# A change to a kernel

A Trainium2 kernel in raw Bass. Each change is traced through the code before it is run; then its result is given, and at the end why.

## The inputs

The reference program's inputs, by name, type and shape:

~~~text
x: float32 [128, 64, 256]
adj: int32 [128, 64, 64]
L0_gnn_W_proj: float32 [256, 256]
L0_gnn_W_att: float32 [8, 64]
L0_gnn_b_att: float32 [8]
L1_gnn_attn_w: float32 [3, 512]
L1_gnn_attn_b: float32 [3]
L1_gnn_W1: float32 [3, 256, 1024]
L1_gnn_b1: float32 [3, 1024]
L1_gnn_W2: float32 [3, 1024, 256]
L1_gnn_b2: float32 [3, 256]
L1_gnn_g1: float32 [3, 256]
L1_gnn_beta1: float32 [3, 256]
L1_gnn_g2: float32 [3, 256]
L1_gnn_beta2: float32 [3, 256]
~~~

## The kernel

This version passes the check below. Parts that the changes do not touch are left out, as marked.

~~~python
from contextlib import ExitStack
import concourse.bass as bass
from concourse import mybir
F32 = mybir.dt.float32
F32R = mybir.dt.float32r
I32 = mybir.dt.int32
ALU = mybir.AluOpType
ACT = mybir.ActivationFunctionType
AX = mybir.AxisListType.X
P = 128
NEG = -1e30
SLOPE = 0.2
EPS = 1e-5
def at_least(eng, sem, value):
    if not isinstance(value, int) or value > 0:
        eng.wait_ge(sem, value)
def pause(eng, sem, value, own):
    if not isinstance(value, int) or value > 0:
        eng.wait_ge(sem, value)
        eng.sem_inc(own, 1)
class Steps:
    def __init__(self, eng, sem, per):
        self.eng, self.sem, self.per, self.base, self.k = eng, sem, per, 0, 0
    def unit(self, n):
        assert self.k in (0, self.per), self.k
        self.base, self.k = n * self.per, 0
# ... lines 27 to 29 left out
    def done(self, instruction):
        self.k += 1
        instruction.then_inc(self.sem, 1)
    def wait(self):
        self.eng.wait_ge(self.sem, self.base + self.k)
def graph_net(nc, x, adj, w_proj, w_att, b_att, attn_w, attn_b, w1, b1, w2, b2, g1, beta1, g2, beta2, out):
    B, N, D = x.shape
    H, K2 = w_att.shape
    HK = K2 // 2
    L, _, F = w1.shape
    NT = B * N // P
    GPT = P // N
    KD = D // P
    CF = F // P
    TG = 4
    NG = NT // TG
    TOK = TG * P
    QG = 4
    LAPS = NG // QG
    SLOTS = L * QG
    WC = D + 2 * H
    HC = HK + 1
# ... lines 52 to 58 left out
    def row(ap, n):
        return ap.rearrange("(a n) -> a n", a=1).broadcast_to([P, n])
    ctx = ExitStack()
    with ctx:
        def sb(name, shape, dt=F32, where=None):
            return (where or ctx).enter_context(nc.sbuf_tensor(name, shape, dt))
        def sem(name):
            return ctx.enter_context(nc.semaphore(name))
        bank = [ctx.enter_context(nc.psum_tensor(f"bank{i}", [P, 512], F32)) for i in range(6)]
        heads2 = ctx.enter_context(nc.psum_tensor("bank6_7", [P, 2, 512], F32))
        bank += [heads2[:, 0, :], heads2[:, 1, :]]
        ident = sb("ident", [P, P])
        node_of = sb("node_of", [P, N])
        same_graph = sb("same_graph", [P, P])
        minus_half = sb("minus_half", [P, TG])
        w1_hi, w1_lo = (sb(n, [P, L, KD, F], F32R) for n in ("w1_hi", "w1_lo"))
        w2_hi, w2_lo = (sb(n, [P, L, CF, D], F32R) for n in ("w2_hi", "w2_lo"))
        b1_col = sb("b1_col", [P, L, CF])
        g1_col = sb("g1_col", [P, L, KD])
        g1_row = sb("g1_row", [P, L, D])
        att_row = sb("att_row", [P, L, 2, D])
        attb_row = sb("attb_row", [P, L])
        XR = QG * TG
        xin = sb("xin", [P, XR, D])
        adjin = sb("adjin", [P, XR, N], I32)
        x_cur = xin[:].rearrange("p (g t) d -> p g t d", g=QG)
        adj_raw = adjin[:].rearrange("p (g t) j -> p g t j", g=QG)
# ... lines 86 to 89 left out
        raw = sb("raw_weights", [P, L, KD * F])
        raw_end = raw[:].rearrange("p l f -> p (l f)")
        TP = TG // 2
        def in_raw(at, *shape):
# ... lines 94 to 99 left out
        mask = in_raw(0, QG, TG * N).rearrange("p g (t j) -> p g t j", t=TG)
        x_other = in_raw(1024, 2, TP * D).rearrange("p g (t d) -> p g t d", t=TP)
        diag_hi, diag_lo = (sb(n, [P, TG, N], F32R) for n in ("diag_hi", "diag_lo"))
        mask_sum = in_raw(2048, TG, N)
        scored2, leaky2, shifted2 = (in_raw(at, TG, N) for at in (2560, 2816, 3072))
# ... lines 105 to 109 left out
        ve_a, ve_f, ng_a, ng_f = (sb(n, [P, TG]) for n in ("ve_a", "ve_f", "ng_a", "ng_f"))
        rs_a, rs_f, nm_a, nm_f = (sb(n, [P, TG]) for n in ("rs_a", "rs_f", "nm_a", "nm_f"))
        first = ExitStack()
        second = ExitStack()
        with first:
            wcat = sb("wcat", [P, KD, WC], where=first)
            batt_row = sb("batt_row", [P, H], where=first)
            b1_raw = sb("b1_raw", [P, L, CF], where=first)
            beta1_col = sb("beta1_col", [P, L, KD], where=first)
            beta1_parts = sb("beta1_parts", [P, L, KD, 2], F32R, where=first)
            s_w1 = [sem(f"w1_loaded{l}") for l in range(L)]
            s_w2, s_ready = sem("w2_loaded"), sem("w2_seen")
            s_col, s_rows, s_cat, s_batt = sem("columns_loaded"), sem("rows_loaded"), sem("wcat_loaded"), sem("batt_loaded")
            s_fill, s_const, s_same = sem("consts_filled"), sem("consts_made"), sem("same_graph_made")
            s_su = sem("wcat_steps")
            s_bias, s_b1, s_beta = sem("bias_products"), sem("bias_kept"), sem("beta_parts_made")
            s_whi, s_wlo, s_w2lo = sem("weight_hi"), sem("w1_lo_made"), sem("w2_lo_made")
            W1P, W2P = KD * F // 4, L * CF * D // (NT - 16)
            hrelu = sb("hrelu", [P, 2, D], where=first)
            hT = sb("hT", [P, 2, D], where=first)
            xh = sb("xh", [P, 4, H, HC], where=first)
            xh_other = sb("xh_other", [P, 4, HP, HC], where=first)
            src_hi, src_lo = (sb(n, [P, 4, H], F32R, where=first) for n in ("src_hi", "src_lo"))
            a_dst = sb("a_dst", [P, 4, H], where=first)
            dst_diag = sb("dst_diag", [P, 2, H, N], where=first)
            no_edge = sb("no_edge", [P, 2, N], F32R, where=first)
# ... lines 136 to 145 left out
            watt_row = scratch[:, 0:2 * D].rearrange("p (i h k) -> p i h k", i=2, h=H)
            prod = scratch[:, 2 * D:3 * D].rearrange("p (h k) -> p h k", h=H)
            stats = sb("stats", [P, 2, 6], where=first)
            mv = sb("mv", [P, 4, 2, 2], where=first)
            vare, neg, rstd, nmr = (sb(n, [P, 4, 2], where=first) for n in ("vare", "neg", "rstd", "nmr"))
# ... lines 151 to 156 left out
            q_xp, q_xh, q_asd, q_diag = sem("q_proj"), sem("q_xh"), sem("q_src_dst"), sem("q_diag")
            q_bc, q_d, q_e = sem("q_masked_spread"), sem("q_shifted"), sem("q_weights")
            q_cp, q_identr, q_xs, q_own_pe = sem("q_scores_kept"), sem("q_ident_r"), sem("q_xh_other"), sem("q_tensor_paused")
# ... lines 160 to 166 stand in the diff
                    step(tau, tau)
                with eng.Fori(HEAD // 4, NT // 4) as i:
                    for t in range(4):
                        step(i * 4 + t, t)
# ... lines 171 to 173 left out
            def has(T):
                return not isinstance(T, int) or 0 <= T < NT
            def w1_parts(tau):
                return W1_PARTS.get(tau, ()) if isinstance(tau, int) else ()
            def w1_part(w, part):
                return w[:, part // 4].rearrange("p c f -> p (c f)")[:, part % 4 * W1P:(part % 4 + 1) * W1P]
            def splits_w2(tau):
                return not isinstance(tau, int)
# ... lines 182 to 187 left out
            def first_sync(sp, tail):
# ... lines 189 to 198 left out
                with nc.allow_non_contiguous_dma(reason="small columns, broadcast rows"):
                    load_group(0, 0)
                    for k in range(KD):
                        sp.dma_start(wcat[:, k, 0:D], w_proj[k * P:(k + 1) * P, :]).then_inc(s_cat, 16)
                    for i in range(2):
                        sp.dma_start(watt_row[:, i], w_att[:, i * HK:(i + 1) * HK].rearrange("(a h) k -> a h k", a=1)
                                     .broadcast_to([P, H, HK])).then_inc(s_cat, 16)
# ... lines 206 to 218 stand in the diff
                    pause(sp, q_xs, 32 * T, q_own_sp)
                    sp.dma_start(xh_other[0:N, r % 4], xh[N:P, r % 4, 0:HP]).then_inc(q_xs, 16)
                    sp.dma_start(xh_other[N:P, r % 4], xh[0:N, r % 4, HP:H]).then_inc(q_xs, 16)
                def step(tau, t, m):
                    if has(tau - 4):
                        exchange(tau - 4, t - 4)
                    if t % 4 == 3 and (not isinstance(tau, int) or 4 <= m + 2 < NG):
                        pause(sp, q_res, (m - 1) * 4, q_own_sp)
                        load_group(m + 2, (t // 4 + 2) % 4)
                    if t % 4 == 1 and (not isinstance(tau, int) or 0 <= m - 3 < NG):
# ... lines 229 to 234 stand in the diff
                for tau in range(NT - 16, NT + LAG):
                    step(tau, tau, tau // 4)
                    tail(tau)
                for g in range((NT + LAG - 2) // 4 - 2, NG):
                    store_group(g, g % 2)
            def first_tensor(pe, tail):
                def step(tau, t):
                    T, r = tau - 8, (t - 8)
                    if has(T):
# ... lines 244 to 246 left out
                        for p in range(HP):
                            for e in range(2):
                                for g in range(GPT):
                                    rows = slice(e * N, (e + 1) * N)
                                    value = xh[rows, r % 4, e * HP + p, :] if e == g else xh_other[rows, r % 4, p, :]
                                    mm = pe.matmul(heads2[g * N:(g + 1) * N, e, p * P:p * P + HC],
                                                   weights_T[rows, r % 2, p, g * N:(g + 1) * N], value, start=True, stop=True)
                        mm.then_inc(q_ag, 1)
                    T, r = tau - 2, (t - 2)
                    if has(T):
# ... lines 257 to 260 left out
                        for k in range(KD):
                            mm = pe.transpose(bank[r % 2][:, k * P:(k + 1) * P], hrelu[:, r % 2, k * P:(k + 1) * P], ident[:])
                        mm.then_inc(q_tr, 1)
                    T, r = tau - 7, (t - 7)
                    if has(T):
                        pe.wait_ge(q_e, T + 1)
                        at_least(pe, q_ev, T)
                        for p in range(HP):
                            mm = pe.transpose(bank[5][:, p * P:(p + 1) * P], weights[:, p].rearrange("p e j -> p (e j)"), ident[:])
                        mm.then_inc(q_wt, 1)
# ... lines 271 to 286 left out
                    if has(T):
                        if isinstance(T, int) and T == 0:
                            pe.wait_ge(s_su, 2 * KD * 2)
# ... lines 290 to 292 left out
                        for k in range(KD):
                            mm = pe.matmul(bank[2 + r % 2][:, 0:WC], hT[:, r % 2, k * P:(k + 1) * P], wcat[:, k, :],
                                           start=(k == 0), stop=(k == KD - 1))
                        mm.then_inc(q_xp, 1)
                steps(pe, step, tail)
            def first_scalar(act, tail):
                def step(tau, t):
# ... lines 300 to 309 left out
                    if has(T):
# ... lines 311 to 315 left out
                        act.copy(xh[:, r % 4, :, 0:HK], bank[2 + r % 2][:, 0:D].rearrange("p (h k) -> p h k", h=H)).then_inc(q_xh, 1)
# ... lines 317 to 329 left out
                    if has(T):
                        act.wait_ge(q_nmr, T + 1)
                        at_least(act, q_tr, T - 1)
                        act.activation(hrelu[:, r % 2, :], xin[:, T % XR, :], ACT.Relu,
                                       bias=nmr[:, r % 4, 0:1], scale=rstd[:, r % 4, 0:1]).then_inc(q_h, 1)
# ... lines 335 to 346 left out
                    if has(T):
# ... lines 348 to 350 left out
                        act.activation(x_act[:, T % 8, :],
                                       x_res[:, T % 8, :], ACT.Relu,
                                       bias=nmr[:, (r + 1) % 4, 1:2], scale=rstd[:, (r + 1) % 4, 1:2]).then_inc(q_act, 1)
                    if isinstance(tau, int) and tau == HEAD - 1:
                        act.wait_ge(s_w2, 16 * L)
                        act.sem_inc(s_ready, 1)
                steps(act, step, tail)
            def first_gpsimd(pool, tail):
                pool.memset(ident[:], 0.0).then_inc(s_fill, 1)
                pool.memset(node_of[:], 0.0).then_inc(s_fill, 1)
# ... lines 361 to 370 left out
                def step(tau, t):
                    if splits_w2(tau):
                        pool.wait_ge(s_whi, 4 * L + 1 + (tau - HEAD))
                        pool.tensor_tensor(w2_part(w2_lo, tau), raw_part(tau),
                                           w2_part(w2_hi, tau).bitcast(F32), ALU.subtract).then_inc(s_w2lo, 1)
# ... lines 376 to 386 left out
                    if has(T):
# ... lines 388 to 390 left out
                        pool.tensor_tensor(x_res[:, T % 8, :], headout[:], xin[:, T % XR, :], ALU.add).then_inc(q_res, 1)
                    T, r = tau - 4, (t - 4)
                    if has(T):
                        pool.wait_ge(q_asd, 3 * T + 2)
                        at_least(pool, q_bc, T - 1)
                        for hs in (slice(0, H // 2), slice(H // 2, H)):
                            pool.tensor_tensor(dst_diag[:, r % 2, hs], node_of[:].unsqueeze(1).broadcast_to([P, H // 2, N]),
                                               a_dst[:, r % 4, hs].unsqueeze(2).broadcast_to([P, H // 2, N]),
                                               ALU.mult).then_inc(q_diag, 1)
                    if counted(tau):
                        pool.wait_ge(q_rs, tau + 1)
                        pool.tensor_tensor(nmr[:, t % 4, :], neg[:, t % 4, :], rstd[:, t % 4, :], ALU.mult).then_inc(q_nmr, 1)
                steps(pool, step, tail)
            def first_vector(dve, tail):
                dve.memset(same_graph[:], 0.0).then_inc(s_same, 1)
# ... lines 406 to 430 stand in the diff
                        dve.tensor_scalar(no_edge[:, r % 2], adjin[:, T % XR, :], 0.0, NEG, ALU.is_le, ALU.mult).then_inc(q_ne, 1)
                    if has(tau):
                        if t % 4 == 0:
                            pause(dve, q_ld, 32 * (tau // 4 + 1), q_own)
                        dve.bn_stats(stats[:, 0, :], xin[:, tau % XR, :]).then_inc(q_s0, 1)
                    if isinstance(tau, int) and tau == HEAD - 1:
                        dve.wait_ge(s_col, 48)
                        dve.tensor_copy(beta1_parts[:, :, :, 0], beta1_col[:]).then_inc(s_beta, 1)
                        dve.wait_ge(s_beta, 1)
                        dve.tensor_tensor(beta1_parts[:, :, :, 1], beta1_col[:], beta1_parts[:, :, :, 0].bitcast(F32),
                                          ALU.subtract).then_inc(s_beta, 1)
                    scores = tau - 6
                    if has(scores):
                        score.unit(scores)
                        dve.wait_ge(q_cp, scores + 1)
# ... lines 446 to 451 left out
                    if has(scores):
                        score.wait()
# ... lines 454 to 463 left out
                    if has(T):
                        dve.wait_ge(q_xh, T + 1)
                        at_least(dve, q_bc, T - 3)
                        dve.tensor_copy(src_hi[:, r % 4, :], bank[2 + r % 2][:, D:D + H]).then_inc(q_asd, 1)
# ... lines 468 to 473 left out
                    if counted(tau):
                        dve.wait_ge(q_mean, tau + 1)
                        dve.tensor_scalar(neg[:, t % 4].unsqueeze(2), mv[:, t % 4, :, 0:1], -1.0, None, ALU.mult)
                        dve.tensor_scalar(vare[:, t % 4].unsqueeze(2), mv[:, t % 4, :, 1:2], EPS, None, ALU.add).then_inc(q_mv, 1)
                    if has(scores):
                        score.wait()
# ... lines 480 to 483 left out
                    if has(T):
                        heads.wait()
# ... lines 486 to 490 left out
                    if has(T):
# ... lines 492 to 494 left out
                        X = bank[2 + r % 2]
                        dve.tensor_tensor(a_dst[:, r % 4, :], X[:, D + H:D + 2 * H], batt_row[:], ALU.add).then_inc(q_asd, 1)
# ... lines 497 to 505 left out
        with second:
            nT_hi, nT_lo = (sb(n, [P, 2, KD, TOK], F32R, where=second) for n in ("nT_hi", "nT_lo"))
# ... lines 508 to 512 left out
            HID, FF = (bank[0], bank[1], bank[4]), (bank[2], bank[3])
            SPREAD = ATT_T = bank[5]
            AGG = NT_B = (bank[6], bank[7])
            BEHIND = 2
            s_in = [sem(f"group_loaded{g}") for g in range(QG)]
# ... lines 518 to 526 left out
            s_spread, s_sc, s_sh, s_at = sem("dst_spread"), sem("score_steps"), sem("shifted_ready"), sem("attn_ready")
            s_atT, s_atk, s_agg = sem("attn_T_ready"), sem("attn_T_kept"), sem("aggregated")
            s_inv, s_u, s_sta, s_mva = sem("row_sums"), sem("residual_a"), sem("a_stats"), sem("a_mean_var")
            s_rsa, s_nma, s_n = sem("a_rstd"), sem("a_shift"), sem("n_ready")
            s_nT, s_nhi, s_nlo, s_base = sem("nT"), sem("nT_hi_ready"), sem("nT_lo_ready"), sem("base_ready")
            s_b, s_g2, s_c1 = sem("bias_rows_loaded"), sem("g2_rows_loaded"), sem("c1_row_made")
            b2_row = y_tok[:, 0, 0:L, :]
# ... lines 534 to 540 stand in the diff
            def first_part_over(eng):
                eng.wait_ge(q_act, NT)
                eng.wait_ge(q_nmr, NT + 9)
                eng.wait_ge(q_vh, 2 * NT)
                eng.wait_ge(q_ag, NT)
                eng.wait_ge(q_st, 32 * NG)
            def layer_group(s):
                return s % SLOTS // QG, s % QG
            def ahead(s, last):
                return [not last or s + n < SLOTS for n in (1, 2, 3)]
            def second_sync(sp):
                def load(lap, g):
                    n = lap * QG + g
                    sp.dma_start(x_cur[:, g], act_d[:, bass.ts(n, TG), :]).then_inc(s_in[g], 16)
                    sp.dma_start(adj_raw[:, g], adj_v[:, bass.ts(n, TG), :]).then_inc(s_in[g], 16)
# ... lines 556 to 558 left out
                def tail(tau):
                    g, at = divmod(tau - (NT - 3), 4)
# ... lines 561 to 563 left out
                    if tau == NT + 4:
                        sp.wait_ge(s_w2lo, NT - HEAD)
                        exchange(0, 0)
                        exchange(0, 1)
                def before():
                    first_part_over(sp)
                    with nc.allow_non_contiguous_dma(reason="broadcast rows"):
                        for dst, src, done in ((c1_row[:], beta1, s_b), (b2_row, b2, s_b),
                                               (g2_row[:], g2, s_g2), (beta2_row[:], beta2, s_g2)):
                            sp.dma_start(dst.rearrange("p l d -> p (l d)"),
                                         row(src.rearrange("l d -> (l d)"), L * D)).then_inc(done, 16)
# ... lines 575 to 588 left out
                def exchange(i, s):
                    l, g = layer_group(s)
                    V = i * SLOTS + s
# ... lines 592 to 599 left out
                def some(i, which, last):
                    for s in which:
                        nxt, nxt2, nxt3 = ahead(s, last)
# ... lines 603 to 614 left out
            def second_tensor(pe):
# ... lines 616 to 622 left out
                def turn_attn(V, s):
                    pe.wait_ge(s_at, V + 1)
                    for t in range(TP):
                        mm = pe.transpose(ATT_T[:, t * P:(t + 1) * P], attn[:, t].rearrange("p e j -> p (e j)"), ident[:])
                    mm.then_inc(s_atT, 1)
                def aggregate(V, s):
# ... lines 629 to 631 left out
                    for t in range(TP):
                        for e in range(2):
                            for g in range(GPT):
                                rows = slice(e * N, (e + 1) * N)
                                value = x_cur[rows, q, e * TP + t, :] if e == g else x_other[rows, s % 2, t, :]
                                mm = pe.matmul(AGG[e][g * N:(g + 1) * N, t * D:(t + 1) * D],
                                               attn_T[rows, t, g * N:(g + 1) * N], value, start=True, stop=True)
                    mm.then_inc(s_agg, 1)
                def turn_n(V, s):
                    for k in range(KD):
                        if k == 0:
                            pe.wait_ge(s_n, TG * (V + 1))
                        for t in range(TG):
                            mm = pe.transpose(NT_B[k][:, t * P:(t + 1) * P], n_tok[:, s % 2, t, k * P:(k + 1) * P], ident[:])
                        mm.then_inc(s_nT, 1)
                def hidden(U, s, c):
                    l, g = layer_group(s)
                    if c == 0:
                        pe.wait_ge(s_nlo, KD * (U + 1))
                    at_least(pe, s_split, CF * U + c - 2)
                    for k in range(KD):
                        for p, (w, a) in enumerate(((w1_hi, nT_hi), (w1_hi, nT_lo), (w1_lo, nT_hi))):
                            mm = pe.matmul(HID[(CF * s + c) % 3][:], w[:, l, k, c * P:(c + 1) * P], a[:, s % 2, k, :],
                                           start=(k == 0 and p == 0), stop=(k == KD - 1 and p == 2))
                    mm.then_inc(s_hid, 1)
                def output(U, s, c):
                    l, g = layer_group(s)
                    r = (CF * s + c) % HRING
                    pe.wait_ge(s_split, CF * U + c + 1)
                    if c == 0:
                        at_least(pe, s_y, TG * U)
                    for t in range(TG):
                        for p, (a, w) in enumerate(((hid_hi, w2_hi), (hid_hi, w2_lo), (hid_lo, w2_hi))):
                            mm = pe.matmul(FF[t // 2][:, (t % 2) * D:(t % 2 + 1) * D], a[:, r, t * P:(t + 1) * P],
# ... lines 666 to 703 stand in the diff
                    for done, count in ((q_hT, NT), (q_xh, NT), (q_asd, 3 * NT), (q_vs, 2 * NT), (q_cp, NT), (s_b1, 2)):
                        pe.wait_ge(done, count)
                def some(i, which, last):
                    for s in which:
                        U = i * SLOTS + s
                        nxt, nxt2, nxt3 = ahead(s, last)
                        for c in range(CF):
# ... lines 711 to 721 stand in the diff
                        for c in range(CF - BEHIND, CF):
                            output(U, s, c)
                first_tensor(pe, tail)
                slots(pe, before, some, lambda U: None)
            def second_scalar(act):
                def gelu(U, s, c):
                    l, g = layer_group(s)
                    h = HID[(CF * s + c) % 3]
                    act.wait_ge(s_hid, CF * U + c + 1)
                    act.activation(h[:], h[:], ACT.Gelu, bias=b1_col[:, l, c:c + 1]).then_inc(s_gelu, 1)
                def high(U, s, c):
                    act.wait_ge(s_gelu, CF * U + c + 1)
                    at_least(act, s_ff, CF * U + c + 1 - HRING)
                    act.copy(hid_hi[:, (CF * s + c) % HRING, :], HID[(CF * s + c) % 3][:]).then_inc(s_hi, 1)
# ... lines 736 to 740 left out
                def exp(V, s):
                    act.wait_ge(s_sh, V + 1)
                    at_least(act, s_atT, V)
                    act.activation(attn.rearrange("p t e j -> p e t j"),
                                   shifted2.rearrange("p (e t) j -> p e t j", e=2), ACT.Exp).then_inc(s_at, 1)
# ... lines 746 to 749 left out
                def norm_n(V, s):
                    act.wait_ge(s_nma, V + 1)
                    for t in range(TG):
                        act.activation(n_tok[:, s % 2, t, :], n_tok[:, s % 2, t, :], ACT.Identity, bias=nm_a[:, t:t + 1],
                                       scale=rs_a[:, t:t + 1]).then_inc(s_n, 1)
                def split_n(V, s):
                    l, g = layer_group(s)
                    for k in range(KD):
                        act.wait_ge(s_nT, KD * V + k + 1)
                        act.activation(nT_hi[:, s % 2, k, :], NT_B[k][:], ACT.Copy, scale=g1_col[:, l, k:k + 1]).then_inc(s_nhi, 1)
                def tail(tau):
                    if tau == NT + 7:
                        exp(0, 0)
                    if tau == NT + 8:
                        keep_attn(0, 0)
# ... lines 765 to 783 stand in the diff
                                norm_n(U + 1, s + 1)
                            if nxt and c == 5:
                                split_n(U + 1, s + 1)
                        if nxt2:
                            exp(U + 2, s + 2)
                def after(U):
                    norm_y(U, (SLOTS - 1) % 2, range(TG))
                first_scalar(act, tail)
                slots(act, before, some, after)
            def second_gpsimd(pool):
                pool.sem_inc(s_fin, 4)
                pool.sem_inc(s_x, 8)
                HALF = (slice(0, TG // 2), slice(TG // 2, TG))
                def post(i, s):
# ... lines 798 to 802 left out
                    for h in HALF:
                        pool.tensor_tensor(xg[:, h], y[:, h], g2_row[:, l].unsqueeze(1).broadcast_to([P, TG // 2, D]),
                                           ALU.mult).then_inc(s_x, 1)
                    for n, h in enumerate(HALF):
                        pool.wait_ge(s_x, 4 * U + 9 + n)
                        pool.tensor_tensor(xg[:, h], xg[:, h], beta2_row[:, l].unsqueeze(1).broadcast_to([P, TG // 2, D]),
                                           ALU.add).then_inc(s_x, 1)
                def finish(i, s):
                    l, g = layer_group(s)
                    U = i * SLOTS + s
                    if s % SLOTS // QG == L - 1:
                        pool.wait_ge(s_res[g % 2], 16 * (i * (QG // 2) + g // 2 + 1))
                        for n, h in enumerate(HALF):
                            pool.wait_ge(s_x, 4 * U + 11 + n)
                            pool.tensor_tensor(x_fin[:, g % 2, h], x_fin[:, g % 2, h], y_tok[:, s % 2, h],
                                               ALU.add).then_inc(s_fin, 1)
                def make_base(V, s):
                    l, g = layer_group(s)
                    pool.wait_ge(s_n, TG * (V + 1))
                    pool.wait_ge(s_nT, KD * (V + 1))
                    base = n_tok[:, s % 2]
                    for h in HALF:
                        pool.tensor_tensor(base[:, h], base[:, h], g1_row[:, l].unsqueeze(1).broadcast_to([P, TG // 2, D]),
                                           ALU.mult).then_inc(s_base, 1)
                    for n, h in enumerate(HALF):
                        pool.wait_ge(s_base, 4 * V + 1 + n)
                        pool.tensor_tensor(base[:, h], base[:, h], c1_row[:, l].unsqueeze(1).broadcast_to([P, TG // 2, D]),
                                           ALU.add).then_inc(s_base, 1)
                def scale_n(V):
# ... lines 832 to 835 left out
                    pool.tensor_tensor(nm_a[:], ng_a[:], rs_a[:], ALU.mult).then_inc(s_nma, 1)
                def scale_y(U):
# ... lines 838 to 840 left out
                    pool.wait_ge(s_rsf, U + 1)
                    pool.tensor_tensor(nm_f[:], ng_f[:], rs_f[:], ALU.mult).then_inc(s_nmf, 1)
                def before():
# ... lines 844 to 850 stand in the diff
                def some(i, which, last):
                    for s in which:
                        U = i * SLOTS + s
                        nxt, nxt2, nxt3 = ahead(s, last)
# ... lines 855 to 859 left out
                        if nxt:
# ... lines 861 to 870 left out
            def second_vector(dve):
                score = Steps(dve, s_sc, 9)
                def low(U, s, c):
                    r = (CF * s + c) % HRING
                    dve.wait_ge(s_hi, CF * U + c + 1)
                    dve.tensor_tensor(hid_lo[:, r, :], HID[(CF * s + c) % 3][:], hid_hi[:, r, :].bitcast(F32),
                                      ALU.subtract).then_inc(s_split, 1)
                def take_y(i, s):
                    U = i * SLOTS + s
                    dve.wait_ge(s_ff, CF * (U + 1))
                    dve.wait_ge(s_base, 4 * U + 4)
                    dve.wait_ge(s_x, 4 * U + 4)
                    if 0 <= s - 2 - (L - 1) * QG:
                        dve.wait_ge(s_fin, 2 * (i * QG + s + 1 - (L - 1) * QG))
                    elif s < 2:
                        dve.wait_ge(s_fin, 2 * (i * QG + s + 1))
                    for t in range(TG):
                        dve.tensor_tensor(y_tok[:, s % 2, t, :], FF[t // 2][:, (t % 2) * D:(t % 2 + 1) * D], n_tok[:, s % 2, t, :],
                                          ALU.add).then_inc(s_y, 1)
# ... lines 890 to 893 left out
                def spread_y(U):
# ... lines 895 to 899 left out
                    dve.tensor_scalar(ng_f[:].unsqueeze(2), mv_f[:, :, 0:1], -1.0, None, ALU.mult)
                    dve.tensor_scalar(ve_f[:].unsqueeze(2), mv_f[:, :, 1:2], EPS, None, ALU.add).then_inc(s_vef, 1)
                def dots_of(i, s, ts):
                    l, g = layer_group(s)
                    V = i * SLOTS + s
                    if ts[0] == 0:
                        if l == 0:
                            dve.wait_ge(s_in[g], 32 * (i + s // SLOTS + 1))
                        else:
                            dve.wait_ge(s_x, 4 * (V - QG) + 12)
                    for t in ts:
                        for j, dst in enumerate((s_src, s_dst)):
                            n = 2 * t + j
# ... lines 913 to 925 stand in the diff
                    dve.tensor_tensor(diag_hi[:], node_of[:].unsqueeze(1).broadcast_to([P, TG, N]),
                                      dst_hi[:].bitcast(F32).unsqueeze(2).broadcast_to([P, TG, N]), ALU.mult).then_inc(s_dg, 1)
# ... lines 928 to 942 stand in the diff
                    score.resume(V, 3)
                    score.wait()
                    dve.wait_ge(s_spread, V + 1)
                    for t in range(TG):
                        score.done(dve.scalar_tensor_tensor(scored2[:, t, :], SPREAD[:, t * N:(t + 1) * N], src_b[:, t:t + 1],
                                                            mask[:, g, t, :], ALU.add, ALU.add))
                    score.wait()
                    score.done(dve.scalar_tensor_tensor(leaky2, scored2, SLOPE, scored2, ALU.mult, ALU.max))
                    score.wait()
                    score.done(dve.tensor_reduce(top2[:], leaky2, AX, ALU.max))
                    score.wait()
                    at_least(dve, s_at, V)
                    dve.tensor_tensor(shifted2, leaky2, top2[:].unsqueeze(2).broadcast_to([P, TG, N]),
                                      ALU.subtract).then_inc(s_sh, 1)
                def row_sums(V):
                    dve.wait_ge(s_at, V + 1)
                    dve.tensor_reduce(row_sum[:].rearrange("p (e t) -> p e t", e=2), attn.rearrange("p t e j -> p e t j"),
                                      AX, ALU.add).then_inc(s_inv, 1)
# ... lines 961 to 963 left out
                def residual(i, s):
                    l, g = layer_group(s)
                    V = i * SLOTS + s
                    dve.wait_ge(s_agg, V + 1)
                    dve.wait_ge(s_inv, 2 * V + 2)
                    for t in range(TG):
                        dve.scalar_tensor_tensor(n_tok[:, s % 2, t, :], AGG[t // 2][:, (t % 2) * D:(t % 2 + 1) * D],
                                                 row_inv[:, t:t + 1], x_cur[:, g, t, :], ALU.mult, ALU.add).then_inc(s_u, 1)
# ... lines 972 to 975 left out
                def spread_n(V):
# ... lines 977 to 981 left out
                    dve.tensor_scalar(ng_a[:].unsqueeze(2), mv_a[:, :, 0:1], -1.0, None, ALU.mult)
                    dve.tensor_scalar(ve_a[:].unsqueeze(2), mv_a[:, :, 1:2], EPS, None, ALU.add).then_inc(s_vea, 1)
                def split_n(V, s):
                    l, g = layer_group(s)
                    for k in range(KD):
                        dve.wait_ge(s_nhi, KD * V + k + 1)
                        dve.scalar_tensor_tensor(nT_lo[:, s % 2, k, :], NT_B[k][:], g1_col[:, l, k:k + 1],
                                                 nT_hi[:, s % 2, k, :].bitcast(F32), ALU.mult, ALU.subtract).then_inc(s_nlo, 1)
# ... lines 990 to 997 stand in the diff
                        dots_of(0, 0, range(2, 4))
                        diagonal(0, 0)
# ... lines 1000 to 1005 stand in the diff
                        row_invs(0)
                        residual(0, 0)
                        stats_n(0, 0)
                        spread_n(0)
                    if tau == NT + 9:
# ... lines 1011 to 1016 stand in the diff
                    dve.wait_ge(s_b1, 1)
                    dve.tensor_tensor(b1_col[:], products[:, :, :, 1], b1_col[:], ALU.add).then_inc(s_b1, 1)
# ... lines 1019 to 1026 stand in the diff
                        nxt, nxt2, nxt3 = ahead(s, last)
                        if s > 0:
                            take_y(i, s - 1)
                        if nxt:
                            row_sums(U + 1)
                        if s > 0:
                            stats_y(U - 1, s - 1)
                        if nxt:
                            row_invs(U + 1)
                        if s > 0:
# ... lines 1037 to 1052 stand in the diff
                        low(U, s, 6)
                        if nxt3:
                            dots_of(i, s + 3, range(0, 2))
                        low(U, s, 7)
                        if nxt3:
                            dots_of(i, s + 3, range(2, 4))
                            diagonal(i, s + 3)
                def after(U):
                    take_y(LAPS - 1, SLOTS - 1)
                    stats_y(U, SLOTS - 1)
# ... lines 1063 to 1102 left out
~~~

## The check

Each version is built for the chip and then run in the instruction-level simulator with its race detector on. The run must end, and the outputs must be finite and agree with the reference within bounds. A version can fail by a data race, a semaphore race, a deadlock, NaN or inf, wrong values, a read of memory that it has not written, or a refusal by the build. The simulator fills memory that was never written with NaN and refuses most reads of bytes that still belong to an earlier tile.

## Change 1, to the kernel above

~~~diff
--- before.py
+++ after.py
@@ -160,7 +160,7 @@
             q_wt, q_ev, q_ag = sem("q_weights_T"), sem("q_weights_T_kept"), sem("q_heads")
             q_res, q_mean, q_act = sem("q_res"), sem("q_mean"), sem("q_act")
             HEAD, LAG = 16, 10
-            W1_PARTS = {5: (0, 1), 6: (2, 3), 7: (4, 5), 8: (6, 7), 9: (8,), 10: (9,), 11: (10,), 12: (11,)}
+            W1_PARTS = {6: (0, 1), 7: (2, 3), 8: (4, 5), 9: (6, 7), 10: (8, 9), 11: (10,), 12: (11,)}
             assert W2P * (NT - HEAD) == L * CF * D
             def steps(eng, step, tail):
                 for tau in range(HEAD):
@@ -206,13 +206,19 @@
                     sp.dma_start(batt_row[:], row(b_att, H)).then_inc(s_batt, 16)
                     for g in range(1, 4):
                         load_group(g, g)
-                    for col, src, n in ((beta1_col, beta1, KD), (g1_col, g1, KD), (b1_raw, b1, CF)):
-                        sp.dma_start(col[:], src.rearrange("l (c p) -> p l c", p=P)).then_inc(s_col, 16)
-                    sp.dma_start(g1_row[:].rearrange("p l d -> p (l d)"),
-                                 row(g1.rearrange("l d -> (l d)"), L * D)).then_inc(s_rows, 16)
-                    sp.dma_start(att_row[:].rearrange("p l a d -> p (l a d)"),
-                                 row(attn_w.rearrange("l d -> (l d)"), L * 2 * D)).then_inc(s_rows, 16)
-                    sp.dma_start(attb_row[:], row(attn_b, L)).then_inc(s_rows, 16)
+                def constants(tau):
+                    with nc.allow_non_contiguous_dma(reason="small columns, broadcast rows"):
+                        for at, col, src, n in ((6, beta1_col, beta1, KD), (7, g1_col, g1, KD), (8, b1_raw, b1, CF)):
+                            if tau == at:
+                                sp.dma_start(col[:], src.rearrange("l (c p) -> p l c", p=P)).then_inc(s_col, 16)
+                        if tau == 9:
+                            sp.dma_start(g1_row[:].rearrange("p l d -> p (l d)"),
+                                         row(g1.rearrange("l d -> (l d)"), L * D)).then_inc(s_rows, 16)
+                        if tau == 10:
+                            sp.dma_start(att_row[:].rearrange("p l a d -> p (l a d)"),
+                                         row(attn_w.rearrange("l d -> (l d)"), L * 2 * D)).then_inc(s_rows, 16)
+                        if tau == 12:
+                            sp.dma_start(attb_row[:], row(attn_b, L)).then_inc(s_rows, 16)
                 def exchange(T, r):
                     pause(sp, q_xh, T + 1, q_own_sp)
                     pause(sp, q_ag, T - 3, q_own_sp)
@@ -229,6 +235,7 @@
                         store_group(m - 3, (t // 4 - 3) % 2)
                 for tau in range(16):
                     step(tau, tau, tau // 4)
+                    constants(tau)
                 with sp.Fori(1, NT // 16 - 1) as i:
                     for t in range(16):
                         step(i * 16 + t, t, i * 4 + t // 4)
@@ -406,25 +413,28 @@
                 dve.wait_ge(s_same, 1)
                 for g in range(GPT):
                     dve.memset(same_graph[g * N:(g + 1) * N, g * N:(g + 1) * N], 1.0).then_inc(s_same, 1)
-                dve.wait_ge(s_cat, 16 * (KD + 2))
-                done = 0
-                for k in range(KD):
-                    for i in range(2):
-                        if done:
-                            dve.wait_ge(s_su, done)
-                        dve.tensor_tensor(prod[:], wcat[:, k, 0:D].rearrange("p (h k) -> p h k", h=H), watt_row[:, i],
-                                          ALU.mult).then_inc(s_su, 1)
-                        dve.wait_ge(s_su, done + 1)
-                        dve.tensor_reduce(wcat[:, k, D + i * H:D + (i + 1) * H], prod[:], AX, ALU.add).then_inc(s_su, 1)
-                        done += 2
                 dve.memset(xh[:, :, :, HK:HC], 1.0).then_inc(q_zero, 1)
                 dve.memset(mv[:], 0.0).then_inc(q_zero, 1)
                 dve.wait_ge(q_zero, 2)
                 dve.wait_ge(s_const, 3)
                 dve.tensor_copy(ident_r[:], ident[:]).then_inc(q_identr, 1)
+                def att_columns():
+                    dve.wait_ge(s_cat, 16 * (KD + 2))
+                    done = 0
+                    for k in range(KD):
+                        for i in range(2):
+                            if done:
+                                dve.wait_ge(s_su, done)
+                            dve.tensor_tensor(prod[:], wcat[:, k, 0:D].rearrange("p (h k) -> p h k", h=H), watt_row[:, i],
+                                              ALU.mult).then_inc(s_su, 1)
+                            dve.wait_ge(s_su, done + 1)
+                            dve.tensor_reduce(wcat[:, k, D + i * H:D + (i + 1) * H], prod[:], AX, ALU.add).then_inc(s_su, 1)
+                            done += 2
                 score = Steps(dve, q_vs, 2)
                 heads = Steps(dve, q_vh, 2)
                 def step(tau, t):
+                    if isinstance(tau, int) and tau == 2:
+                        att_columns()
                     T, r = tau - 4, (t - 4)
                     if has(T):
                         at_least(dve, q_bc, T - 1)
@@ -534,7 +544,7 @@
             def slots(eng, before, some, after):
                 before()
                 some(0, range(2), False)
-                with eng.Fori(0, LAPS - 1) as i:
+                for i in range(LAPS - 1):
                     some(i, range(2, SLOTS + 2), False)
                 some(LAPS - 1, range(2, SLOTS), True)
                 after((LAPS - 1) * SLOTS + SLOTS - 1)
@@ -666,38 +676,40 @@
                                            w[:, l, c, :], start=(c == 0 and t % 2 == 0 and p == 0),
                                            stop=(c == CF - 1 and p == 2), skip_group_check=True)
                     mm.then_inc(s_ff, 1)
-                def bias(l):
+                def bias(l, cs):
                     if l == 0:
                         pe.wait_ge(q_hT, NT)
                         pe.wait_ge(s_beta, 2)
                         pe.wait_ge(s_whi, 4 * L)
                         pe.wait_ge(s_wlo, 4 * L)
-                    for c in range(CF):
+                    for c in cs:
                         at = 2 * (l * CF + c)
                         for k in range(KD):
                             for w in (w1_hi, w1_lo):
                                 mm = pe.matmul(bank[0][:, at:at + 2], w[:, l, k, c * P:(c + 1) * P], beta1_parts[:, l, k, :],
                                                start=(c == 0 and k == 0 and w is w1_hi and l == 0),
                                                stop=(k == KD - 1 and w is w1_lo), skip_group_check=True)
-                    mm.then_inc(s_bias, 1)
+                    if cs[-1] == CF - 1:
+                        mm.then_inc(s_bias, 1)
                 def tail(tau):
                     if tau == NT + 5:
-                        bias(0)
-                    if tau == NT + 7:
-                        bias(1)
-                        bias(2)
+                        bias(0, range(CF))
                     if tau == NT + 6:
                         pe.wait_ge(s_samer, 1)
                         pe.wait_ge(q_ev, NT)
                         spread(0, 0)
+                        bias(1, range(CF // 2))
+                    if tau == NT + 7:
+                        bias(1, range(CF // 2, CF))
                     if tau == NT + 8:
                         turn_attn(0, 0)
                     if tau == NT + 9:
                         pe.wait_ge(q_vh, 2 * NT)
                         aggregate(0, 0)
+                        bias(2, range(CF))
                 def before():
+                    turn_n(0, 0)
                     spread(1, 1)
-                    turn_n(0, 0)
                     pe.wait_ge(s_whi, 4 * L + NT - HEAD)
                     pe.wait_ge(s_wlo, 4 * L)
                     pe.wait_ge(s_w2lo, NT - HEAD)
@@ -711,11 +723,11 @@
                             hidden(U, s, c)
                             if c >= BEHIND:
                                 output(U, s, c - BEHIND)
-                            if nxt and c == 0:
+                            if nxt and c == (1 if U == 0 else 0):
                                 turn_attn(U + 1, s + 1)
-                            if nxt and c == 1:
+                            if nxt and c == (2 if U == 0 else 1):
                                 aggregate(U + 1, s + 1)
-                            if nxt2 and c == 2:
+                            if nxt2 and c == (5 if U == 0 else 2):
                                 spread(U + 2, s + 2)
                             if nxt and c == 5:
                                 turn_n(U + 1, s + 1)
@@ -765,19 +777,20 @@
                 def before():
                     norm_n(0, 0)
                     act.wait_ge(s_col, 48)
-                    act.wait_ge(s_b1, 2)
                     first_part_over(act)
                     split_n(0, 0)
-                    exp(1, 1)
+                    act.wait_ge(s_b1, 2)
                 def some(i, which, last):
                     for s in which:
                         U = i * SLOTS + s
                         nxt, nxt2, nxt3 = ahead(s, last)
                         for c in range(CF):
                             gelu(U, s, c)
-                            if nxt and c == 0:
+                            if nxt and c == (1 if U == 0 else 0):
                                 keep_attn(U + 1, s + 1)
                             high(U, s, c)
+                            if U == 0 and c == 0:
+                                exp(1, 1)
                             if s > 0 and c in (2, 3):
                                 norm_y(U - 1, (s - 1) % 2, range(2 * c - 4, 2 * c - 2))
                             if nxt and c == 4:
@@ -844,7 +857,6 @@
                     scale_n(0)
                     pool.wait_ge(s_rows, 16 * 3)
                     pool.wait_ge(s_b, 32)
-                    pool.wait_ge(s_sh, 2)
                     pool.tensor_tensor(c1_row[:], c1_row[:], b2_row, ALU.add).then_inc(s_c1, 1)
                     pool.wait_ge(s_c1, 1)
                     pool.wait_ge(s_g2, 32)
@@ -913,13 +925,26 @@
                             at_least(dve, s_dots, 8 * V + n)
                             dve.tensor_tensor_reduce(dots, x_cur[:, g, t, :], att_row[:, l, j, :], 1.0, 0.0,
                                                      ALU.mult, ALU.add, dst[:, t:t + 1]).then_inc(s_dots, 1)
+                def make_mask(i, s):
+                    l, g = layer_group(s)
+                    V = i * SLOTS + s
+                    score.unit(V)
+                    if l == 0:
+                        dve.wait_ge(s_in[g], 32 * (i + s // SLOTS + 1))
+                        score.done(dve.tensor_tensor(mask_sum, adj_raw[:, g], node_of[:].unsqueeze(1).broadcast_to([P, TG, N]),
+                                                     ALU.add))
+                        score.wait()
+                        score.done(dve.tensor_scalar(mask[:, g], mask_sum, 0.0, NEG, ALU.is_le, ALU.mult))
+                        score.wait()
+                    else:
+                        score.k += 2
+                        dve.sem_inc(s_sc, 2)
                 def diagonal(i, s):
                     l, g = layer_group(s)
                     V = i * SLOTS + s
                     dve.wait_ge(s_dots, 2 * TG * (V + 1))
                     at_least(dve, s_spread, V)
                     dve.tensor_copy(dst_hi[:], s_dst[:]).then_inc(s_dhi, 1)
-                    score.unit(V)
                     score.done(dve.tensor_scalar(src_b[:], s_src[:], attb_row[:, l:l + 1], None, ALU.add))
                     dve.wait_ge(s_dhi, 2 * V + 1)
                     dve.tensor_tensor(dst_lo[:], s_dst[:], dst_hi[:].bitcast(F32), ALU.subtract).then_inc(s_dhi, 1)
@@ -928,15 +953,6 @@
                     dve.wait_ge(s_dhi, 2 * V + 2)
                     dve.tensor_tensor(diag_lo[:], node_of[:].unsqueeze(1).broadcast_to([P, TG, N]),
                                       dst_lo[:].unsqueeze(2).broadcast_to([P, TG, N]), ALU.mult).then_inc(s_dg, 1)
-                    if l == 0:
-                        score.done(dve.tensor_tensor(mask_sum, adj_raw[:, g], node_of[:].unsqueeze(1).broadcast_to([P, TG, N]),
-                                                     ALU.add))
-                        score.wait()
-                        score.done(dve.tensor_scalar(mask[:, g], mask_sum, 0.0, NEG, ALU.is_le, ALU.mult))
-                        score.wait()
-                    else:
-                        score.k += 2
-                        dve.sem_inc(s_sc, 2)
                 def scores(i, s):
                     l, g = layer_group(s)
                     V = i * SLOTS + s
@@ -990,8 +1006,10 @@
                 def tail(tau):
                     if tau == NT:
                         dve.tensor_copy(same_graph_r[:], same_graph[:]).then_inc(s_samer, 1)
+                    if tau == NT + 3:
+                        dve.wait_ge(s_w2lo, NT - HEAD)
+                        make_mask(0, 0)
                     if tau == NT + 4:
-                        dve.wait_ge(s_w2lo, NT - HEAD)
                         dve.wait_ge(s_rows, 16 * 3)
                         dots_of(0, 0, range(0, 2))
                     if tau == NT + 5:
@@ -1000,6 +1018,7 @@
                     if tau == NT + 6:
                         scores(0, 0)
                     if tau == NT + 7:
+                        make_mask(0, 1)
                         dots_of(0, 1, range(0, 2))
                     if tau == NT + 8:
                         row_sums(0)
@@ -1011,6 +1030,7 @@
                         dots_of(0, 1, range(2, 4))
                         diagonal(0, 1)
                 def before():
+                    dots_of(0, 2, range(0, 2))
                     dve.wait_ge(s_bias, L)
                     products = bank[0][:, 0:2 * L * CF].rearrange("p (l c e) -> p l c e", l=L, e=2)
                     dve.tensor_tensor(b1_col[:], products[:, :, :, 0], b1_raw[:], ALU.add).then_inc(s_b1, 1)
@@ -1019,8 +1039,6 @@
                     first_part_over(dve)
                     split_n(0, 0)
                     scores(0, 1)
-                    dots_of(0, 2, range(TG))
-                    diagonal(0, 2)
                 def some(i, which, last):
                     for s in which:
                         U = i * SLOTS + s
@@ -1037,16 +1055,26 @@
                             spread_y(U - 1)
                         low(U, s, 0)
                         low(U, s, 1)
+                        if U == 0:
+                            make_mask(0, 2)
                         if nxt:
                             residual(i, s + 1)
                             stats_n(U + 1, s + 1)
                         low(U, s, 2)
                         if nxt:
                             spread_n(U + 1)
+                        if U == 0:
+                            dots_of(0, 2, range(2, 4))
                         low(U, s, 3)
-                        if nxt2:
+                        if U == 0:
+                            diagonal(0, 2)
+                        elif nxt2:
                             scores(i, s + 2)
                         low(U, s, 4)
+                        if U == 0:
+                            scores(0, 2)
+                        if nxt3:
+                            make_mask(i, s + 3)
                         low(U, s, 5)
                         if nxt:
                             split_n(U + 1, s + 1)
~~~

### Trace

1. Hunks, in diff order.
   - `W1_PARTS`: the 12 w1 parts move to taus 6..12 (s_whi, s_wlo).
   - Sync: the s_col and s_rows loads move into `constants(tau)`, taus 6..12.
   - Vector: the `prod`/`wcat` work moves into `att_columns()` at tau 2 (s_cat, s_su).
   - `slots`: `Fori` becomes a Python loop.
   - Tensor: `bias(l, cs)` is cut up (bank 0, s_bias). `turn_n(0, 0)` goes before `spread(1, 1)`, and turn_attn/aggregate/spread are later at U == 0.
   - Scalar: the s_b1 wait goes below `split_n(0, 0)`, and `exp(1, 1)` and `keep_attn` are later at U == 0.
   - Pool: the wait `s_sh, 2` goes.
   - Vector: `make_mask` leaves `diagonal` (s_sc, mask, mask_sum, s_in). `dots_of(0, 2)`, `diagonal(0, 2)` and `scores(0, 2)` move.

2. Parts. The new map gives 2+2+2+2+2+1+1 = 12, in the order 0..11, and still ends at tau 12. `pe.wait_ge(s_whi, 4 * L)` needs 12 for L = 3. It closes.

3. Constants. s_col gets three 16s and is read as 48; s_rows gets three and is read as `16 * 3`. Both are full totals; the Trainium skill's DMA page warns that with two DMAs in flight on one semaphore a smaller count can be met before the first has fully landed. The first printed reader is at vector tau 15. Sync reaches tau 12 after `exchange(8, ...)` with `q_xh` 9, which needs no vector step of tau 15. No cycle.

4. `att_columns`. It waits only on s_cat (KD + 2 DMAs, 64) and its own s_su. Tensor at T == 0 waits `2 * KD * 2` = 8, and four pairs give 8. The vector queue at taus 0 to 2 needs nothing from the projection in the printed lines. The line that defines scratch is left out; the printed score work starts at tau 6. Closed on what is printed.

5. Unrolling. i is an int, U = 0 only for i = 0, s = 0, and the lap loop starts at s = 2. The U == 0 branches therefore run once.

6. Score counts. Per unit: `make_mask` 2, src_b 1, four scored2, leaky2, top2 = 9. `score.resume(V, 3)` matches. The order of units is make_mask(0), diagonal(0), scores(0) (k = 9), make_mask(1), diagonal(1), scores(1), make_mask(2), diagonal(2), scores(2), make_mask(3). Each `unit` finds k = 9. For l > 0, `dve.sem_inc(s_sc, 2)` comes after the `score.wait()` that followed top2, so no older increment is pending. It closes.

7. Mask memory. `make_mask(0, 0)` at NT+3 writes raw, and the s_w2lo wait moved ahead of it. Does it read adjin of group 0 after the reload? `dve.wait_ge(s_in[g], 32 * ...)` orders that.

8. Can `make_mask(i, s + 3)` after `low(U, s, 4)` block? Its group's former occupant is slot s - 1, whose `take_y` is at the top of slot s. No printed line makes that chain wait for low 5 to 7; the sync lines that issue the load are left out.

9. U == 0 order. Vector `row_sums(1)` waits s_at 2, from `exp(1, 1)` after `high(0)`. That needs hidden(0) and gelu(0), not low(0). `turn_attn(1)` at c == 1 waits the same exp. `keep_attn(1)` after gelu(1) meets it. `output(0)` needs low(0), then `aggregate(1)`, then `residual(0, 1)` after low(1). `diagonal(0, 2)` follows low(3). Tensor at c == 5 needs `s_split` 3 and then 4 before `spread(2)`, and `scores(0, 2)` after low(4) gets it. No cycle.

10. s_src. `dots_of(0, 2, range(0, 2))` overwrites s_src after `diagonal(0, 1)` read it for src_b. The vector queue has waited `s_dhi, 2 * V + 2`, from an instruction after src_b on the same FIFO engine. It closes.

11. Bias in bank 0. Only l = 0, c = 0 has start, so the other columns find their bits clear and overwrite first. `if cs[-1] == CF - 1` gives three increments, and vector waits L = 3. Tensor waits `(s_b1, 2)` before hidden(0) reuses bank 0. The matmuls end in program order, as the Trainium skill's PSUM page says. It closes.

12. Pool without `s_sh, 2`. The add reads c1_row and b2_row, which the DMAs counted in `s_b, 32` wrote. y_tok slot 0 is next written by `take_y`, which waits `s_base, 4 * U + 4`, after pool's add. No printed access is exposed.

13. Scalar `before`. The old order was `act.wait_ge(s_b1, 2)`, `first_part_over(act)`, `split_n(0, 0)`. The new one is `first_part_over(act)`, `split_n(0, 0)`, `act.wait_ge(s_b1, 2)`. What did the old wait protect besides b1_col? `split_n` writes `nT_hi[:, 0, k, :]`, the first tensor of `second`, and `second` opens after `with first:` has closed, so it takes over those bytes. In order, `first` begins with wcat, batt_row, b1_raw, beta1_col, beta1_parts.

14. Bytes per partition. N = 64 and D = 256 follow from `in_raw` (mask 4 * 4 * 64 = 1024, x_other 2 * 2 * 256 = 1024), so KD = 2 and TOK = 512. wcat is 2 * (256 + 2H) * 4, which is 2176 for H = 8 and less for a smaller H. batt_row adds 32, so b1_raw (3 * 8 * 4 = 96) lies near bytes 2208 to 2304. nT_hi slot 0 is bytes 0 to 4095, with k = 1 at 2048 to 4095. Allocated from the same base upwards, k = 1 of `split_n(0, 0)` overwrites b1_raw.

15. Is the reader finished? It is vector's `dve.tensor_tensor(b1_col[:], products[:, :, :, 0], b1_raw[:], ALU.add).then_inc(s_b1, 1)`, after `dve.wait_ge(s_bias, L)` and the new leading `dots_of(0, 2, ...)`. Scalar's waits before the write are s_nma 1, s_col 48, the five counts of `first_part_over`, and `s_nT, KD * V + k + 1`. s_nma comes from vector's tail before this add. The q_ counts belong to the first part. s_nT comes from `turn_n(0, 0)`, now the first item of tensor's `before`; it follows bias(2) in tensor order, which covers beta1_parts, but it precedes tensor's `(s_b1, 2)` wait. None of these follows vector's read of b1_raw. After bias(2) ends, vector's add and the chain turn_n, split_n run free of each other.

16. Vector's own `split_n` and nT_lo come after its add and after its own `dve.wait_ge(s_b1, 1)`, and need no further wait for this. Tensor's hidden(0) waits s_b1. Only scalar's write is exposed.

17. Weighing. Counts, slots and wait cycles hold. The one fault is the SBUF write of nT_hi over b1_raw, unordered with vector's read once the s_b1 wait follows `split_n(0, 0)`. The detector would report it whatever the timing; values might even come out right. The placement of the two stacks rests on the allocator reusing bytes from the same end, which the two stacks and `first_part_over` imply. The forecast is a data race.

Verdict before the run: it fails with a data race (chance of passing: 20 in 100).

### Result

The version failed with a data race.

~~~text
RaceCondition: Single-core race (core 0)
WRITE(nT_hi) without proper synchronization with prior op READ(b1_raw) which is DVE instruction #1085, but this WRITE is only synchronized with DVE instructions through #1063.
Prior Instruction I-18018 : DVE TensorTensor wait:S[bias_products]>=3 out=[dt.float32@b1_col_set:[[24, 128], [1, 24]]] in=[dt.float32@bank0_set:[[512, 128], [2, 24]], dt.float32@b1_raw_set:[[24, 128], [1, 24]]] op=AluOpType.add  update:S[bias_kept]++1
Current Instruction I-12177 : ACT Activation wait:S[nT]>=2 out=[dt.float32r@nT_hi_set+512:[[2048, 128], [1, 512]]] in=[dt.float32@bank6_7_set+512:[[1024, 128], [1, 512]], 0, dt.float32@g1_col_set+1:[[6, 128], [1, 1]], 0] func=ActivationFunctionType.Copy  update:S[nT_hi_ready]++1
~~~

## Trying a fix

Steps 13 to 15 found this fault: I-12177 is the k = 1 write of scalar's `split_n(0, 0)`, and I-18018, DVE #1085, reads `b1_raw`; scalar's waits reach only DVE #1063. A wait for the first `s_b1` increment must precede the split; the second concerns only `b1_col`.

~~~diff
--- before.py
+++ after.py
@@ -779,4 +779,5 @@
                     act.wait_ge(s_col, 48)
                     first_part_over(act)
+                    act.wait_ge(s_b1, 1)
                     split_n(0, 0)
                     act.wait_ge(s_b1, 2)
~~~

The first `s_b1` increment comes from the read of `b1_raw` itself, so the `nT_hi` write now follows it. Vector's second increment follows its own wait for the first, so counting 1 is safe. Vector needs `s_bias` and the loads of group 2 before that add, neither of which should need scalar's split, so no cycle is expected. The remaining risk is a second race hidden in the reordered first slots or in the sync lines left out. Chance of passing: 77 in 100.

The patched version passed the check.

The run confirms that the added wait removes the race and brings no deadlock; it was not run on a chip. The patch cures the fault and gives up the overlap of `split_n(0, 0)` with vector's first add and with what vector's queue does ahead of it, the leading `dots_of(0, 2, range(0, 2))` included. Waiting for 2 at the same place would also do, with more order. "Concerns only `b1_col`" is too narrow: the second add also reads `products[:, :, :, 1]` in bank 0. The forecast's "should need" rested partly on left-out lines.

## Why change 1 failed

A write into bytes taken over from a closed scope has to follow the last read of their former tensor. That comes from the message and from the code's `where=first` and `where=second`. Before the change, `act.wait_ge(s_b1, 2)` stood ahead of the split. The Trainium skill's page on the architecture's big picture calls unsynced access to the same memory a real hazard.

On a chip. The bias could be read after it is overwritten; whether the timing there would lose the race is not run.

The trace in hindsight. Steps 13 to 15 decided it. Two details are off without touching the verdict: in step 6 the first `unit` finds k = 0, which the assert also allows, and in step 15 s_nma is incremented by pool after it computes nm_a, not on the vector queue.

Step 14 rested on the order of allocation and on H, which is 8 by the input list (`L0_gnn_W_att`: [8, 64]); the message settles the overlap, though not the byte range 2208 to 2304. Steps 4 and 8 leaned on left-out lines (scratch's definition, the sync loads). The patched version keeps the change at both places, and the check finds nothing there. Step 16's "Only scalar's write is exposed" agrees with the patch, which adds a wait on scalar alone. The removed s_sh wait of step 12 also stays removed in the patched version.

To carry over. When a wait is moved below a write into a tensor whose bytes are reused from a closed allocation scope, list every late reader and writer of those bytes in the old scope and check that the order that remains still covers each one, even if the wait's name points to a different buffer.
